# A change to a kernel

A Trainium2 kernel in raw Bass. Each change is traced through the code before it is run; then its result is given, and at the end why.

## The inputs

From the reference program:

~~~python
kernel_name = 'mk_gnn_preln_d2_gnn_r8_d3d61d'
~~~

The reference program's inputs, by name, type and shape:

~~~text
x: float32 [1250, 1024]
src: int32 [20000]
dst: int32 [20000]
edge_weight: float32 [20000]
L0_gnn_wenc: float32 [500, 1024]
L0_gnn_benc: float32 [500]
L0_gnn_wdec: float32 [1024, 500]
L0_gnn_bdec: float32 [1024]
L0_gnn_conv_weight: float32 [500, 500]
L0_gnn_lin_weight: float32 [500, 500]
L1_gnn_W: float32 [1024, 1024]
L1_gnn_b: float32 [1024]
~~~

## The kernel

This version passes the check below. Parts that the changes do not touch are left out, as marked.

~~~python
from contextlib import ExitStack
import concourse.bass as bass
from concourse import mybir
ALU = mybir.AluOpType
ACT = mybir.ActivationFunctionType
AX = mybir.AxisListType.X
F32 = mybir.dt.float32
F32R = mybir.dt.float32r
F16 = mybir.dt.float16
BF16 = mybir.dt.bfloat16
I32 = mybir.dt.int32
U32 = mybir.dt.uint32
U8 = mybir.dt.uint8
NODES, D, F, EDGES = 1250, 1024, 500, 20000
P = 128
T = 10
KD = D // P
KF = 4
FP = KF * P
B = 2 * P
NB = 5
S = 500
NS = 3
W = 25
NW = NODES // W
WS = S // W
WC = W * T
SUB = 5
SD = W // SUB
KC = SD * T
ROWS = NODES // SD
EP = 125
RG = ROWS // EP
ALIGN = 16
ROW = 128
HC = EDGES // ALIGN // EP
CH = EDGES // EP
RING = 3
UNITS = 6
STG = 4
PIECE = 5
XBANKS = 6
LATE = 2
XRING = 6
WPARTS = 2
LAG = 2
SIGS = 4
FIRST = 6
AHEAD = 3
OPEN = 4.0
PAIR = 2
IDLE = (20, 4, 4, 4, 2)
EARLY = [(0, 0, k) for k in range(3)] + [(1, 0, k) for k in range(3)] + [(0, 1, 0), (0, 1, 1), (0, 0, 3), (0, 1, 2), (0, 1, 3)]
EARLY += [(0, 0, 4), (0, 1, 4), (0, 0, 5), (0, 1, 5), (0, 0, 6), (0, 1, 6), (1, 0, 3), (0, 0, 7), (0, 1, 7), (1, 0, 4), (1, 0, 5), (1, 0, 6), (1, 0, 7)]
HSCALE = 1024.0
DEGREES = ((0,), (1, 2), (3,), (4, 5), (6,), (7, 8), (9,), (), (), ())
BY_DMA = 3
XSCALE = 1024.0
UNIT_SCALE = 2.0 ** -7
MAGIC = 12582912.0
HALF_EXP = 14
EXP_MASK = 0x7F800000
EXP_ONE = 1 << 23
LEAST = 2.0 ** -40
SUMS = 4.0
Z_BOUND = 32.0 * HSCALE * SUMS
EPS = 1e-5
KEY, SLO, W1, W2 = range(4)
NODESP = P * T
HK = KD // 2
LEFTS = 4
ZCOLS = 2 * P * NB
PRODUCTS = (
    ((0, 1), 0, (0, 0)),
    ((0, 0), 1, (0, 0)),
    ((0, 0), 1, (1, 0)),
    ((1, 0), 1, (1, 1)),
    ((0, 1), 1, (0, 1)),
    ((0, 0), 2, (1, 1)),
    ((1, 1), 2, (1, 0)),
)
NP = len(PRODUCTS)
HALVED = [("o", NP - 2, NB - 1), ("o", NP - 1, NB - 1)]
FINAL = {out: p for p, (_, _, out) in enumerate(PRODUCTS)}
CHAIN = {p: max([q for q in range(p) if PRODUCTS[q][1] == PRODUCTS[p][1]], default=None) for p in range(NP)}
LEFT_SUMS = {2: ((0, 0), (1, 0), (0, 0)), 4: ((0, 1), (0, 1), (0, 0)), 5: ((0, 0), (1, 1), (0, 0))}
RIGHTS = (
# ... lines 88 to 95 left out
NK = len(RIGHTS) - 2
RIGHT_AT = ((1, 2), (1, 13), (13, 14), (24, 24), (None, 25), (None, 34), (None, 36))
TRADES = ((0, 2), (1, None), (2, 3), (None, 4), (3, None), (4, 5), (None, 6))
def tile_rows(t):
    return min(P, NODES - P * t)
def feat_rows(f):
    return min(P, F - P * f)
def block_cols(b):
    return min(B, NODES - B * b)
def agg_cols(n):
    return min(S, NODES - S * n)
def by_dma(s):
    return s[0] == "t" and s[1] >= BY_DMA
def schedule():
    def turn(b):
        return [("t", b, q) for q in range(KD // 2)]
    def statistics(b):
        return [("stats", 2 * b), ("stats", 2 * b + 1), ("var", 2 * b, 2 * b + 2), ("scale", 2 * b, 2 * b + 2)]
    def norms(b):
        return [("norm", 2 * b), ("norm", 2 * b + 1)]
    def encoder(b):
        return [("e", b, f) for f in range(KF)]
    def lo(*groups):
        return [("lo", *g) for g in groups]
    def mix(*lists):
        return [s for _, _, s in sorted(((j + 0.5) / len(l), i, s) for i, l in enumerate(lists) for j, s in enumerate(l))]
    cut_we = [("cut", "we", k) for k in range(KD)]
    cut_wc = [("cut", "wc", k) for k in range(KF)]
    cut_wl = [("cut", "wl", k) for k in range(KF)]
    opening = [("swl", 0, f) for f in range(KF)]
    t0, t1, e = turn(0), turn(1), encoder(0)
    first, second, third = statistics(0), statistics(1), statistics(2)
    steps = [("idents",)] + first[:3] + [("stats0", 2)] + first[3:] + [("starts",), second[0], norms(0)[0], second[1], norms(0)[1], second[2], ("pads",)]
    steps += cut_we[:3] + t0[:2] + lo(t0[0]) + [t0[2]] + lo(t0[1]) + [t0[3]] + lo(t0[2], t0[3]) + cut_we[3:]
    steps += [second[3]] + norms(1)
    steps += [third[0], e[0], e[1], t1[0], ("spread",), ("parts",)] + lo(e[0]) + [third[1], t1[1], third[2]] + t1[2:] + norms(2)[:1] + lo(t1[0])
    steps += [third[3]] + lo(e[1], t1[1], t1[2], t1[3]) + [e[2], ("weights",), ("fields",)] + lo(e[2]) + [("load", "wc"), e[3]] + norms(2)[1:]
    dense = []
    def both(block):
        return [p for g in block for p in (g, ("lo", *g))]
    third, fourth, fifth = statistics(2), statistics(3), statistics(4)
    beside = {
        (1, 0): turn(2)[:2] + fourth[1:3] + turn(2)[2:], (1, 1): fourth[3:], (1, 2): [("norm", 6)] + fifth[:1], (1, 3): [("norm", 7), ("split", 6), ("turn", 6)],
        (2, 0): [("split", 7), ("turn", 7)] + fifth[1:], (2, 1): [("size", "wc")], (2, 2): both(turn(3)) + [("norm", 8)],
        (2, 3): [("norm", 9), ("split", 8), ("turn", 8), ("spread", "wc")],
        (3, 0): [("split", 9), ("turn", 9), ("limits", "scale")], (3, 1): cut_wc[:1], (3, 2): both(turn(4)), (3, 3): cut_wc[1:2],
        (4, 0): cut_wc[2:3], (4, 1): cut_wc[3:],
    }
    for b in range(1, NB):
        for f in range(KF):
            dense += [("e", b, f)] + ([fourth[0], ("edges",)] if (b, f) == (1, 0) else []) + beside.get((b, f), [])
    dense += [("load", "wl")] + [("g", t) for t in range(4)] + mix(cut_wl, [("g", t) for t in range(4, T)]) + opening[:2]
    for k, s in enumerate([("g", 2), ("g", 4), ("g", 6), ("g", 8)]):
        i = dense.index(s) + 1
        dense[i:i] = [("size", "w1", k)] + [("load", "w1", k + 2)]
    i = dense.index(("g", 0)) + 1
    dense[i:i] = [("load", "w1", k) for k in range(2)]
    def due(w):
        return w + OPEN * (NW - w) / NW
    stream = [(0, ("hot", 0)), (0, ("hot", 1))]
    for w in range(NW):
        stream += [(due(w), ("win", w))]
        j = w - WS - STG
        if j >= 0 and j % 3 == 0 and j // 3 < WS // PIECE:
            stream += [(due(w), ("piece", j // 3))]
        if w + 2 < NW:
            stream += [(due(w), ("hot", w + 2))]
    begin = dense.index(("edges",)) + 1
    total, spent, late = sum(s[0] in ("e", "g", "swl") for s in dense[begin:]), 0, [e[3]]
    for i, s in enumerate(dense + [("end",)]):
# ... lines 166 to 183 left out
    for n in range(NS):
# ... lines 185 to 188 left out
        for k in range(T):
# ... lines 190 to 202 left out
            if n == 1 and k in (1, 2, 3, 4):
                steps += [("size", "w1", KD - 5 + k)] + [("load", "w1", KD - 3 + k)] * (k < 3)
            if n and sums and (n, k) != (1, 0):
                steps += [("rowsum", sums.pop(0))]
# ... lines 207 to 243 left out
def build(nc, x, edge_rows, heads_dst, nat_src, nat_dst, nat_w,
          wenc, benc, wdec, wconv, wlin, w1, b1, out):
    adj = nc.dram_tensor("adj_scratch", (P, NW, WC), F32).ap()
    rest = nc.dram_tensor("rest_scratch", (P, T, NODES), F16).ap()
    row = nc.dram_tensor("row_scratch", (T, P), F32).ap()
    kept = nc.dram_tensor("right_scratch", (NK, P, 2, HK, D // 2), F16).ap()
    bound_row = nc.dram_tensor("bound_scratch", (P, 2), F32).ap()
    STEPS = schedule()
    banks_of, before_in_bank, accs, frees, his, last, turns = {}, {}, {}, {}, {}, {}, {}
    def bank_for(g, first, n):
        i = turns.get((first, n), 0)
        turns[first, n] = i + 1
        banks_of[g] = first + i % n
        before_in_bank[g] = last.get(banks_of[g])
        last[banks_of[g]] = g
    dense = (0, XBANKS)
    for s in STEPS:
# ... lines 261 to 264 left out
        if s[0] == "swl":
            bank_for(("s", s[1], s[2]), *dense)
        elif s[0] in ("t", "e", "g", "z") or s == ("spread", "wc"):
            if not by_dma(s):
                bank_for(s, *dense)
# ... lines 270 to 276 left out
        elif s[0] == "p":
            for i in range(2):
                bank_for((*s, i), *dense)
        if s[0] in ("t", "e", "g", "z", "s", "p", "o", "edges") or s == ("spread", "wc"):
            parts = 2 if s in HALVED else {"s": KF, "p": 2}.get(s[0])
            for g in [s] if parts is None else [(*s, i) for i in range(parts)]:
# ... lines 283 to 290 left out
        elif s == ("limits", "scale"):
            frees["spread", "wc"] = len(frees)
    nth = {(p, b): p * NB + b for p in range(NP) for b in range(NB)}
    sums = {s: i + 1 for i, s in enumerate([s for s in STEPS if s[0] in ("fold", "sum")])}
# ... lines 295 to 297 left out
    with ExitStack() as ctx:
        base = (nc.sbuf_base + 31) // 32 * 32
        def at(name, shape, dt, off):
            n = 1
            for s in shape[1:]:
                n *= s
            assert base + off + n * (1 if dt == U8 else 2 if dt in (F16, BF16) else 4) <= nc.sbuf_usable_end, name
            return nc.alloc_sbuf_tensor_at(name, shape, dt, offset=base + off)
        def sem(name):
            return ctx.enter_context(nc.semaphore(name))
        top = [0]
        def small(name, shape, dt):
            n = 1
            for s in shape[1:]:
                n *= s
            off = top[0]
            top[0] += (n * (2 if dt in (F16, BF16) else 4) + 31) // 32 * 32
            return at(name, shape, dt, off)
# ... lines 316 to 363 left out
        R_HT = (top[0] + 31) // 32 * 32
        R_C = R_HT + 40000
        R_H0T = R_HT + 4 * KD * ZCOLS + 4 * 8192 + 64
        R_STG = R_H0T + 32768
        R_RAW = R_STG + 4000 + SIGS * B * 4
        R_G = R_RAW + 20000
        R_OX = R_G + 40960
        R_X = R_OX + (RING * SUB * (256 + 2 * (1 + WPARTS) * KC) + 31) // 32 * 32
        R_END = max(R_X + 4 * 4096, R_OX + 2 * T * NODESP)
        assert R_C + 32768 <= R_H0T and base + R_END <= nc.sbuf_usable_end, (base + R_END, nc.sbuf_usable_end)
        hT = [at(f"hT{i}", [P, KF, NODES], F32R, R_HT + 20000 * i) for i in range(2)]
        cnt = at("cnt", [P, T, NODESP], F16, R_C)
        h0T = [[at(f"h0T{b}{i}", [P, KD, B], F32R, R_H0T + 16384 * b + 8192 * i) for i in range(2)] for b in range(2)]
        stage = at("stage", [P, STG, WC], F32, R_STG)
        sig = at("sig", [P, SIGS, B], F32, R_STG + 4000)
        counted = at("counted", [P, NODES], F16, R_STG + 4000)
        o_src = at("o_src", [128, RING, SUB, 128], BF16, R_OX)
        o_key = at("o_key", [128, RING, SUB, 1 + WPARTS, KC], F16, R_OX + RING * SUB * 256)
        we = [at(f"we{i}", [P, KD, F], F32R, R_G + 16000 * i) for i in range(2)]
        h0 = [at(f"h0_{i}", [P, D], F32, R_X + 4096 * i if i < 4 else R_G + 32768 + 4096 * (i - 4)) for i in range(XRING)]
        edges = at("edges", [EP, RG, 3, ROW], I32, R_RAW)
        er = [at(f"er{i}", [EP, RG, ROW], F32, R_RAW + 3072 + 1024 * i) for i in range(4)]
        fld = at("fld", [EP, 2, RG, ROW], BF16, R_RAW + 3072 + 1024 * 5)
        weights = at("weights", [EP, WPARTS, RG, ROW], F16, R_RAW + 3072 + 1024 * 6)
        heads_i = at("heads_i", [EP, HC], I32, R_RAW + 10752)
        heads = at("heads", [EP, HC], F32, R_RAW + 10880)
        firsts = at("firsts", [EP, ROWS], F16, R_RAW + 11008)
        x16 = [at(f"x16_{i}", [P, 2, D], F16, R_RAW + 11776 + 4096 * i) for i in range(2)]
        h16T = at("h16T", [P, 2, KD, B], F16, R_RAW)
        before = at("before", [EP, HC, ROWS], F16, R_C)
        ew_raw = at("ew_raw", [EP, CH], F32, R_RAW + 11776 + 4096)
        wc_raw = at("wc_raw", [P, KF, F], F32, R_C + 2 * T * NODESP)
        w1_tile = [at(f"w1_tile{i}", [P, D], F32, R_C + 2 * T * NODESP + 4096 * i) for i in range(2)]
        assert R_C + 2 * T * NODESP + 8192 <= R_H0T
        assert R_C + 2 * T * NODESP + 4 * KF * F <= R_H0T
        wc_abs = at("wc_abs", [P, KF, F], U8, R_RAW + 8192)
        wc = [at(f"wc{i}", [P, KF, F], F32R, R_X + 8000 * i) for i in range(2)]
        g_ = [at(f"g{i}", [P, T, FP], F16, R_G + 2 * T * FP * i) for i in range(2)]
        wl = [at(f"wl{i}", [P, KF, F], F32R, R_H0T + 8000 * i) for i in range(2)]
        units = [at(f"unit{i}", [P, UNITS, S], F16, R_H0T + 16384 + 8000 * i) for i in range(2)]
        gen_i = [at(f"gen_i{i}", [EP, CH], I32, R_H0T + 16384 + 640 * i) for i in range(2)]
        gen = [at(f"gen{i}", [EP, CH], F32, R_H0T + 16384 + 640 * (2 + i)) for i in range(13)]
        gen16 = at("gen16", [EP, CH], BF16, R_H0T + 16384 + 640 * 15)
        gen_src = [at(f"gen_src{i}", [EP, 128], BF16, R_OX + 256 * i) for i in range(4)]
        gen_key = at("gen_key", [EP, WC], BF16, R_OX + 1024)
        rest16 = [at(f"rest16_{i}", [P, WC], F16, R_STG + 2016 + 512 * i) for i in range(2)]
        weighted = at("weighted", [P, NODES], F16, R_STG)
        raw = at("raw", [P, WS, T, W], F32, R_RAW)
        a2 = at("a2", [P, T, NODESP], F16, R_OX)
        st = hT
        wd = [at("wd_hi", [P, KF, D], F32R, R_C + 16384), at("wd_lo", [P, KF, D], F32R, R_C)]
        x1_at = [4096 * i for i in range(4)] + [R_RAW - R_H0T + 3616 + 4096 * i for i in range(4)] + [R_RAW - R_H0T - 480, 16384]
        x1 = [at(f"x1_{t}", [P, D], F32, R_H0T + o) for t, o in enumerate(x1_at)]
        relu1 = at("relu1", [P, 2, D], F32, R_H0T + 20480)
        b1_bc = at("b1_bc", [P, D], F32, R_H0T + 29696)
        bt = at("bt", [P, D], F32, R_H0T + 33792)
        assert R_H0T + 58368 <= R_G
        h1 = [at("h1_hi", [P, T, D], F16, R_G), at("h1_lo", [P, T, D], F16, R_G + 20480)]
        zs = at("zs", [P, KD, ZCOLS], F32, R_HT)
        right_at = R_HT + 4 * KD * ZCOLS
        both = [at(f"right{i}", [P, 2, HK, D // 2], F16, right_at + 16384 * i) for i in range(2)]
        right = [[both[i][:, j, :, :] for j in range(2)] for i in range(2)]
        second, whole = [[at(f"{n}{i}", [P, HK, D // 2], F32, right_at + 16384 * i + 8192 * j) for i in range(2)]
                        for j, n in enumerate(("second", "whole"))]
        left_at = R_H0T + 20480
        left = [at(f"left{j}", [P, LEFTS, HK, P], F16, left_at + 1024 * LEFTS * j) for j in range(2)]
        assert right_at + 32768 <= R_H0T and left_at + 2048 * LEFTS <= R_RAW - 480
        z_scale, w1_scale = [o_scales[:, i:i + 1].bitcast(F32) for i in range(2)]
        cut_of = {
            "we": (at("we_raw", [P, KD, F], F32, R_G + 16000), we),
            "wc": (wc_raw, wc),
            "wl": (at("wl_raw", [P, KF, F], F32, R_H0T + 8000), wl),
            "wd": (at("wd_raw", [P, KF, D], F32, R_G + 4 * T * FP), wd),
        }
        scale_of = [scales[:, i:i + 1].bitcast(F32) for i in range(2)]
        bank = [ctx.enter_context(nc.psum_tensor(f"bank{i}", [128, 512], F32)) for i in range(8)]
        wbank = bank[XBANKS:]
        heads_in = sem("heads_in")
        heads_ready = sem("heads_ready")
        before_ready = sem("before_ready")
        rows_in = sem("rows_in")
        benc_in = sem("benc_in")
        b1_in = sem("b1_in")
        x_in = [sem(f"x_in{t}") for t in range(T)]
        cut_in = {n: sem(f"{n}_in") for n in ("wc", "wl", "wd")}
        we_in = [sem(f"we_in{i}") for i in range(2)]
        w1_in = [sem(f"w1_in{i}") for i in range(len(RIGHTS))]
        kept_out = [sem(f"kept_out{i}") for i in range(NK)]
        kept_in = {p: sem(f"kept_in{p}") for p in range(2, NP)}
        zs_ready = sem("zs_ready")
        pad_ready = sem("pad_ready")
        summed = sem("summed")
        ew_in = sem("ew_in")
        ew_sized = sem("ew_sized")
        ew_spread = sem("ew_spread")
        ew_scale_ready = sem("ew_scale_ready")
        weights_hi = sem("weights_hi")
        g_pad = sem("g_pad")
        sizes_ready = sem("sizes_ready")
        scales_ready = sem("scales_ready")
        w1_tile_in = [sem(f"w1_tile_in{i}") for i in range(2)]
        w1_sized = sem("w1_sized")
        bounds_ready = sem("bounds_ready")
        bounds_out = sem("bounds_out")
        bounds_in = sem("bounds_in")
        o_scales_ready = sem("o_scales_ready")
        left_hi = sem("left_hi")
        left_ready = sem("left_ready")
        mixed = sem("mixed")
        right_hi = sem("right_hi")
        right_ready = sem("right_ready")
        raw_in = [sem(f"raw_in{n}") for n in range(NS)]
        raw_again = sem("raw_again")
        xb_in = [sem(f"xb_in{t}") for t in range(T)]
        stage_out = [sem(f"stage_out{i}") for i in range(STG)]
        out_done = sem("out_done")
        iotas = sem("iotas")
        idents = sem("idents")
        vec = sem("vec")
        blank = sem("blank")
        loops_in = sem("loops_in")
        flipped = sem("flipped")
        starts_acc = sem("starts_acc")
        starts_ready = sem("starts_ready")
        fields_ready = sem("fields_ready")
# ... lines 489 to 501 left out
        cut_hi = sem("cut_hi")
        cut_ready = {n: sem(f"{n}_ready") for n in ("we", "wc", "wl", "wd")}
        sig_ready = sem("sig_ready")
        mv_ready = sem("mv_ready")
# ... lines 506 to 515 left out
        split_ready = sem("split_ready")
        turned = {t: sem(f"turned{t}") for t in range(2 * BY_DMA, T)}
        wl_used = sem("wl_used")
        unit_hi = sem("unit_hi")
# ... lines 520 to 543 left out
        def acc_done(eng, g):
            eng.wait_ge(acc_ready, accs[g] + 1)
        def hi_done(eng, g):
            eng.wait_ge(hi_ready, his[g] + 1)
        def read_done(eng, g):
            if g[0] == "z":
                eng.wait_ge(zs_ready, KD * g[1] + g[2] + 1)
            else:
                eng.wait_ge(bank_free, frees[g] + 1)
        def cut_done(eng, name, k):
            eng.wait_ge(cut_ready[name], k + 1)
        def cut_lo(eng, ops, s):
            raw_w, parts = cut_of[s[1]]
            eng.wait_ge(cut_hi, cuts[s] + 1)
            if s[1] == "wl":
                ops.scalar_tensor_tensor(parts[1][:, s[2], :], raw_w[:, s[2], :], agg_scales[:, 0:1], parts[0][:, s[2], :].bitcast(F32),
                                         ALU.mult, ALU.subtract).then_inc(cut_ready[s[1]], 1)
                return
            ops.tensor_tensor(parts[1][:, s[2], :], raw_w[:, s[2], :], parts[0][:, s[2], :].bitcast(F32),
                              ALU.subtract).then_inc(cut_ready[s[1]], 1)
        def loaded(eng, name, k):
            eng.wait_ge(we_in[k * 2 // KD] if name == "we" else cut_in[name], 16)
        def side(b, place):
            t, h = place
            return zs[:, HK * h:HK * (h + 1), P * (2 * b + t):P * (2 * b + t + 1)]
        def slot_of(i):
            return (i + 1) % 2
        def halves(s):
            if s in HALVED:
                return [((*s, i), slice(256 * i, 256 * (i + 1))) for i in range(2)]
            return [(s, slice(0, 512))]
        def left_free(eng, p, b):
            i = nth[p, b] - LEFTS
            if i >= 0:
                acc_done(eng, halves(("o", i // NB, i % NB))[-1][0])
        @block.sync
        def _(sp):
            def rows(a, t):
                return a[P * t:P * t + tile_rows(t), :]
            def load_raw(n, done):
                sp.dma_start(raw[:, 0:agg_cols(n) // W, :, :].rearrange("p w s d -> p w (s d)"),
                             adj[:, WS * n:WS * n + agg_cols(n) // W, :]).then_inc(done, 16)
            sp.dma_start(heads_i[:], heads_dst).then_inc(heads_in, 16)
            for t in range(XRING):
                sp.dma_start(h0[t][0:tile_rows(t), :], rows(x, t)).then_inc(x_in[t], 16)
                if t == 1:
                    sp.dma_start(ew_raw[:], nat_w).then_inc(ew_in, 16)
                    sp.dma_start(benc_c[:], benc).then_inc(benc_in, 16)
                if t == 3:
# ... lines 593 to 595 left out
            for s in STEPS:
# ... lines 597 to 600 left out
                elif s[0] == "general":
# ... lines 602 to 613 left out
                    sp.wait_ge(stage_ready, NW)
                elif s[0] == "turn":
                    t = s[1]
                    b, j = divmod(t, 2)
                    sp.wait_ge(split_ready, t - 2 * BY_DMA + 1)
                    if b > BY_DMA:
                        hi_done(sp, ("t", b - 1, KD // 2 - 1))
                        read_done(sp, ("t", b - 1, KD // 2 - 1))
                    else:
                        acc_done(sp, ("edges",))
                    for i in range(2):
                        sp.dma_start(h16T[:, i, :, P * j:P * (j + 1)], x16[t % 2][:, i, :], transpose=True).then_inc(turned[t], 16)
                elif s[0] == "t" and s[2] == KD // 2 - 1 and not by_dma(s):
                    acc_done(sp, s)
                    for t in range(2 * s[1] + XRING, min(2 * s[1] + XRING + 2, T)):
                        sp.dma_start(h0[t % XRING][0:tile_rows(t), :], rows(x, t)).then_inc(x_in[t], 16)
                elif s[:2] == ("load", "w1") and len(s) > 2:
                    k = s[2]
                    if k < 2:
                        cut_done(sp, "wc", KF - 1)
                    else:
                        sp.wait_ge(w1_sized, k - 1)
                    sp.dma_start(w1_tile[k % 2][:], w1[P * k:P * (k + 1), :]).then_inc(w1_tile_in[k % 2], 16)
                elif s[0] == "bounds":
# ... lines 638 to 640 left out
                    sp.dma_start(all_sizes[:].rearrange("p q i -> p (q i)"),
                                 bound_row.rearrange("q i -> (q i)").unsqueeze(0).broadcast_to([P, 2 * P])).then_inc(bounds_in, 16)
                elif s == ("load", "wc"):
                    sp.dma_start(cut_of["wc"][0][:], wconv.rearrange("(k p) f -> p k f", p=P)).then_inc(cut_in["wc"], 16)
                elif s == ("load", "wl"):
                    acc_done(sp, ("e", NB - 1, KF - 1))
                    sp.dma_start(cut_of["wl"][0][:], wlin.rearrange("(k p) f -> p k f", p=P)).then_inc(cut_in["wl"], 16)
                elif s == ("load", "w1"):
                    def fourth(h):
                        return w1[512 * h[0]:512 * (h[0] + 1), 512 * h[1]:512 * (h[1] + 1)].rearrange("(k p) f -> p k f", p=P)
                    def bring(i):
                        _, first, minus = RIGHTS[i]
                        sp.dma_start(whole[slot_of(i)][:], fourth(first)).then_inc(w1_in[i], 16)
                        if minus and minus != "before":
                            sp.dma_start(second[slot_of(i)][:], fourth(minus)).then_inc(w1_in[i], 16)
                    acc_done(sp, ("p", T - 1, 1))
                    for i in range(2):
                        bring(i)
                elif s[0] == "trade":
                    for i, j in TRADES:
                        if i is not None:
                            sp.wait_ge(right_ready, HK * (i + 1))
                            sp.dma_start(kept[i], both[slot_of(i)][:]).then_inc(kept_out[i], 16)
                        if j is not None:
                            sp.wait_ge(kept_out[j - 2], 16)
                            bring(j)
                elif s[0] == "fetch":
                    p = s[1]
                    acc_done(sp, halves(("o", p - 2, NB - 1))[-1][0])
                    sp.dma_start(both[p % 2][:], kept[made[p]]).then_inc(kept_in[p], 16)
                elif s[0] == "piece":
                    ws = slice(PIECE * s[1], PIECE * (s[1] + 1))
# ... lines 673 to 690 left out
                elif s[0] == "flip":
                    k = s[1]
                    if k == 0:
                        sp.wait_ge(stage_ready, NW)
                        acc_done(sp, ("g", T - 1))
                        sp.wait_ge(blank, 1)
                    sp.wait_ge(loops_in, k + 1)
                    sp.dma_start(a2[:, :, P * k:P * (k + 1)], cnt[:, k, :], transpose=True).then_inc(flipped, 16)
# ... lines 699 to 730 left out
            sp.wait_ge(out_done, 16 * (2 * T + len(HALVED)))
        @block.gpsimd
        def _(pool):
            def iota(o, pattern, first, step):
                nc.gpsimd.iota(o, pattern, base=first, channel_multiplier=step,
                               allow_small_or_imprecise_dtypes=True).then_inc(iotas, 1)
            iota(lane[:], [[1, 128]], 0, 0)
            iota(pcol[:], [[0, 1]], 0, 1)
            iota(firsts[:], [[SD, ROWS]], 0, 0)
            nc.gpsimd.memset(mv[:], 1.0).then_inc(iotas, 1)
            iota(wbase[:], [[-SD * EP, RG]], 0, -SD)
            iota(iota_s[:], [[1, 128]], 0, 0)
            iota(iota_k[:], [[1, WC]], 1, 0)
            nc.gpsimd.memset(epsc[:], EPS).then_inc(iotas, 1)
            nc.gpsimd.memset(ones[:], 1.0).then_inc(iotas, 1)
            nc.gpsimd.memset(half16[:], 0.5).then_inc(iotas, 1)
            nc.gpsimd.memset(minus_half[:], -0.5).then_inc(iotas, 1)
            pool.wait_ge(iotas, 11)
            for s in STEPS:
                if s == ("g", 0):
                    acc_done(pool, ("e", NB - 1, KF - 1))
                    for i in range(2):
                        nc.gpsimd.memset(g_[i][:, :, F:FP], 0.0).then_inc(g_pad, 1)
                elif s[0] == "starts":
                    pool.wait_ge(starts_ready, 1)
                    for j in range(RG):
                        nc.gpsimd.indirect_dma_start(edges[:, j, :, :].rearrange("p f e -> p (f e)"), None, edge_rows,
                                                     bass.IndirectOffsetOnAxis(ap=start[:, j:j + 1], axis=0)).then_inc(rows_in, 16)
                elif s[0] == "pads":
                    pool.wait_ge(rstd_ready, 2)
                    nc.gpsimd.memset(hT[0][96:128, KF - 1, :].bitcast(F32), 1.0).then_inc(bias_rows, 1)
                    nc.gpsimd.memset(hT[1][96:128, KF - 1, :].bitcast(F32), 0.0).then_inc(bias_rows, 1)
                    pool.wait_ge(bias_rows, 2)
                    nc.gpsimd.memset(cnt[:, :, NODES:NODESP], 0.0).then_inc(blank, 1)
                elif s[0] == "var":
                    t0, t1 = s[1:]
                    pool.wait_ge(var_ready, t0 // 2 + 1)
                    nc.gpsimd.tensor_tensor(std[:, t0:t1], dis[:, t0:t1], minus_half[:, 0:t1 - t0], ALU.pow).then_inc(power_ready, 1)
                    if t0:
                        y, q, var = std[:, t0:t1], dsq[:, t0:t1], dis[:, t0:t1]
                        done = 5 * (t0 // 2 - 1)
                        pool.wait_ge(power_ready, t0 // 2 + 1)
                        nc.gpsimd.tensor_tensor(q, y, y, ALU.mult).then_inc(newton, 1)
                        pool.wait_ge(newton, done + 1)
                        nc.gpsimd.tensor_tensor(q, q, var, ALU.mult).then_inc(newton, 1)
                        nc.gpsimd.tensor_scalar(nbias[:, t0:t1], mv[:, t0:t1, 0], -1.0, None, ALU.mult).then_inc(newton, 1)
                        pool.wait_ge(newton, done + 2)
                        times = XSCALE if t0 >= 2 * BY_DMA else 1.0
                        nc.gpsimd.tensor_scalar(q, q, -0.5 * times, 1.5 * times, ALU.mult, ALU.add).then_inc(newton, 1)
                        pool.wait_ge(newton, done + 4)
                        nc.gpsimd.tensor_tensor(rstd[:, t0:t1], q, y, ALU.mult).then_inc(newton, 1)
                        pool.wait_ge(newton, done + 5)
                        nc.gpsimd.tensor_tensor(nbias[:, t0:t1], nbias[:, t0:t1], rstd[:, t0:t1], ALU.mult).then_inc(rstd_ready, 1)
                elif s[0] == "general":
                    pool.wait_ge(missed_ready, 1)
                    m = pool.value_load(missed[0:1, 0:1], min_val=0, max_val=1)
                    with pool.If(m != 0):
                        pool.wait_ge(stage_ready, NW)
                        nc.gpsimd.memset(dacc[:], 0.0).then_inc(gen_deg, 1)
                        with pool.Fori(0, NW) as w:
                            pool.wait_ge(gen_deg, w + 1)
                            pool.wait_ge(gen_stage, 3 * w + 3)
                            nc.gpsimd.tensor_tensor(dacc[:], dacc[:], stage[:, 1, :], ALU.add).then_inc(gen_deg, 1)
                        pool.wait_ge(gen_deg, NW + 1)
                    pool.wait_ge(stage_ready, NW)
                elif s == ("load", "w1"):
                    acc_done(pool, ("p", T - 1, 1))
                    nc.gpsimd.memset(zs[:, :, NODES:ZCOLS], 0.0).then_inc(pad_ready, 1)
                elif s[0] == "z" and s[2] == 0:
                    b = s[1]
                    m = pool.value_load(missed[0:1, 0:1], min_val=0, max_val=1)
                    with pool.If(m != 0):
                        acc_done(pool, ("z", b - 1, KD - 1) if b else ("p", T - 1, 1))
                        pool.wait_ge(rest_sums, 1)
                        nc.gpsimd.dma_start(a2_rest[:, :, 0:block_cols(b)], rest[:, :, B * b:B * b + block_cols(b)]).then_inc(rest_again, 16)
                        pool.wait_ge(rest_again, 16 * (b + 1))
                    pool.wait_ge(stage_ready, NW)
                elif s[0] == "share":
                    t = s[1]
                    n = tile_rows(t)
                    pool.wait_ge(bt_ready, t + 1)
                    pool.wait_ge(h1_ready, T)
                    nc.gpsimd.tensor_tensor(x1[t][0:n, :], x1[t][0:n, :], bt[0:n, :], ALU.add).then_inc(xo_ready, 1)
        @block.scalar
        def _(act):
            act.wait_ge(iotas, 11)
            nc.scalar.activation(csum[:, 0:1], epsc[:], ACT.Sigmoid)
            act.wait_ge(heads_in, 16)
            nc.scalar.activation(heads[:], heads_i[:], ACT.Copy, bias=-0.5, scale=-1.0).then_inc(heads_ready, 1)
            act.wait_ge(heads_ready, 1)
            for c in range(HC):
                ins = nc.scalar.activation(before[:, c, :], firsts[:], ACT.Sign, bias=heads[:, c:c + 1])
            ins.then_inc(before_ready, 1)
            act.wait_ge(ew_in, 16)
            nc.scalar.activation(ew_raw[:], ew_raw[:], ACT.Abs, accum_out=ew_sizes[:]).then_inc(ew_sized, 1)
            for s in STEPS:
                if s[0] == "norm":
                    t = s[1]
                    n = tile_rows(t)
                    act.wait_ge(rstd_ready, t // 2 + 1)
                    if t >= 2 * BY_DMA:
                        if t >= 2 * BY_DMA + 2:
                            act.wait_ge(turned[t - 2], 32)
                        elif t == 2 * BY_DMA + 1:
                            act.wait_ge(ew_sized, 1)
                        nc.scalar.activation(x16[t % 2][0:n, 0, :], h0[t % XRING][0:n, :], ACT.Relu, bias=nbias[0:n, t:t + 1],
                                             scale=rstd[0:n, t:t + 1])
                    nc.scalar.activation(h0[t % XRING][0:n, :], h0[t % XRING][0:n, :], ACT.Relu, bias=nbias[0:n, t:t + 1],
                                         scale=rstd[0:n, t:t + 1]).then_inc(relu_ready, 1)
                elif s[0] == "roots1":
                    t = s[1]
                    n = tile_rows(t)
                    act.wait_ge(mv_ready, T + t + 1)
                    nc.scalar.activation(std[0:n, t:t + 1], mv[0:n, t:t + 1, 1], ACT.Sqrt, bias=epsc[0:n, :]).then_inc(std_ready, 1)
                elif s[:2] == ("size", "w1"):
                    k = s[2]
                    act.wait_ge(w1_tile_in[k % 2], 16 * (k // 2 + 1))
                    nc.scalar.activation(w1_tile[k % 2][:], w1_tile[k % 2][:], ACT.Abs, accum_out=w1_sizes[:, k:k + 1]).then_inc(w1_sized, 1)
                elif s == ("size", "wc"):
                    loaded(act, "wc", 0)
                    nc.scalar.activation(wc_abs[:], wc_raw[:], ACT.Abs, accum_out=sizes[:]).then_inc(sizes_ready, 1)
                elif s[0] == "degree":
                    k = s[1]
                    act.wait_ge(cnt_ready, NW)
                    read_done(act, ("e", NB - 1, KF - 1))
                    if k:
                        act.wait_ge(deg_parts, k)
                    nc.scalar.activation(counted[:], cnt[:, k, 0:NODES], ACT.Copy, accum_out=deg[:, k:k + 1]).then_inc(deg_parts, 1)
                elif s[0] == "degrees":
                    act.wait_ge(deg_sums, 1)
                    nc.scalar.activation(dsq[:], deg[:], ACT.Sqrt).then_inc(dsq_ready, 1)
                elif s[0] == "cut":
# ... lines 863 to 868 left out
                    if s[1] == "wd":
                        act.wait_ge(rows_summed, T)
                        act.wait_ge(flipped, 16 * T)
                    if s[1] == "wc":
                        act.wait_ge(split_ready, T - 2 * BY_DMA)
                    nc.scalar.copy(parts[0][:, s[2], :], raw_w[:, s[2], :]).then_inc(cut_hi, 1)
                elif s[0] == "t":
# ... lines 876 to 879 left out
                    if by_dma(s):
                        for t in (2 * b, 2 * b + 1):
                            act.wait_ge(turned[t], 32)
                        nc.scalar.copy(h0T[b % 2][0][:, 2 * q:2 * q + 2, 0:n], h16T[:, 0, 2 * q:2 * q + 2, 0:n]).then_inc(hi_ready, 1)
                        continue
# ... lines 885 to 887 left out
                elif s[0] == "e":
# ... lines 889 to 894 left out
                    if (b, f) == (0, KF - 1):
                        act.wait_ge(bias_rows, 2)
                    unscale = 1.0 / XSCALE if b >= BY_DMA else 1.0
                    nc.scalar.activation(hT[0][0:m, f, B * b:B * b + n], bank[banks_of[s]][0:m, 0:n], ACT.Sigmoid,
                                         bias=benc_c[0:m, f:f + 1], scale=unscale)
# ... lines 900 to 929 left out
                elif s[0] == "general":
                    act.wait_ge(missed_ready, 1)
                    m = act.value_load(missed[0:1, 0:1], min_val=0, max_val=1)
                    with act.If(m != 0):
# ... lines 934 to 936 left out
                        with act.Fori(0, NW) as w:
                            act.wait_ge(gen_used, CH * w + CH + 1)
                            act.wait_ge(gen_deg, w + 1)
                            nc.scalar.copy(stage[:, 0, :], wbank[0][:, WC:2 * WC]).then_inc(gen_stage, 1)
# ... lines 941 to 1020 left out
        def _(dve):
            chain = [0]
            v = nc.vector
            def link(ins):
                chain[0] += 1
                ins.then_inc(vec, 1)
                dve.wait_ge(vec, chain[0])
            def divide(o, tmp, a, n):
                link(v.tensor_scalar(tmp, a, 1.0 / n, -(n - 1) / (2.0 * n), ALU.mult, ALU.add))
                link(v.tensor_scalar(o, tmp, MAGIC, MAGIC, ALU.add, ALU.subtract))
            def statistics(t, src, n, rows, parts=(0, 1)):
                for i in parts:
                    if n > 1 and i == 0:
                        dve.wait_ge(mv_ready, n - 1)
                    ins = v.bn_stats(stats[0:rows, t % 2, i, :], src[:, 512 * i:512 * (i + 1)])
                if parts == (0,):
                    return
                link(ins)
                v.bn_aggr(mv[0:rows, t, :], stats[0:rows, t % 2, :, :].rearrange("p a b -> p (a b)")).then_inc(mv_ready, 1)
            def norm1(t):
                n = tile_rows(t)
                dve.wait_ge(mv_ready, T + t + 1)
                dve.wait_ge(std_ready, t + 1)
                r, m = rstd[0:n, t:t + 1], nbias[0:n, t:t + 1]
                link(v.reciprocal(r, std[0:n, t:t + 1]))
                link(v.tensor_tensor(r, r, dis_s[0:n, t:t + 1], ALU.mult))
                v.scalar_tensor_tensor(m, mv[0:n, t, 0:1], -1.0, r, ALU.mult, ALU.mult).then_inc(rstd_ready, 1)
# ... lines 1048 to 1050 left out
            for s in STEPS:
# ... lines 1052 to 1104 left out
                    dve.wait_ge(weights_hi, 1)
                    v.scalar_tensor_tensor(weights[:, 1, :, :], wt, scale_of[1][0:EP, :], weights[:, 0, :, :], ALU.mult, ALU.subtract).then_inc(fields_ready, 1)
                elif s[0] == "missed":
                    dve.wait_ge(cols_ready, 1)
                    v.tensor_scalar(missed[:], wbank[0][0:1, 2 * ROWS:2 * ROWS + 1], float(EDGES), None, ALU.is_lt).then_inc(missed_ready, 1)
                elif s[0] == "hot":
                    w = s[1]
                    if w >= RING:
                        dve.wait_ge(pair_used, w - RING + 1)
                    r = w % RING
                    ws = slice(SUB * w, SUB * (w + 1))
                    lanes = iota_s[:].rearrange("p (c i) -> p c i", i=2).unsqueeze(1).broadcast_to([128, SUB, 64, 2])
                    places = iota_k[:, 0:KC].rearrange("p (c i) -> p c i", i=2).unsqueeze(1).broadcast_to([128, SUB, KC // 2, 2])
                    key = o_key[:, r, :, 0, :].rearrange("p w (c i) -> p w c i", i=2)
                    v.tensor_tensor(key, places, kkey[:, ws, :].unsqueeze(2).broadcast_to([128, SUB, KC // 2, 2]),
                                    ALU.is_equal).then_inc(key_ready, 1)
                    v.tensor_tensor(o_src[:, r, :, :].rearrange("p w (c i) -> p w c i", i=2), lanes,
                                    skey[:, ws, :].unsqueeze(2).broadcast_to([128, SUB, 64, 2]), ALU.is_equal)
                    dve.wait_ge(key_ready, w + 1)
                    shape = [128, SUB, WPARTS, KC // 2, 2]
                    v.tensor_tensor(o_key[:, r, :, 1:, :].rearrange("p w n (c i) -> p w n c i", i=2), key.unsqueeze(2).broadcast_to(shape),
                                    wq[:, ws, :, :].unsqueeze(3).broadcast_to(shape), ALU.mult).then_inc(pair_ready, 1)
                elif s[0] == "split":
                    t = s[1]
                    n = tile_rows(t)
                    dve.wait_ge(relu_ready, t + 1)
                    if t >= 2 * BY_DMA + 2:
                        dve.wait_ge(turned[t - 2], 32)
                    v.tensor_tensor(x16[t % 2][0:n, 1, :], h0[t % XRING][0:n, :], x16[t % 2][0:n, 0, :],
                                    ALU.subtract).then_inc(split_ready, 1)
                elif s[:2] == ("lo", "t"):
                    s = s[1:]
                    b, q = s[1:]
                    n = block_cols(b)
                    hi_done(dve, s)
                    if by_dma(s):
                        for t in (2 * b, 2 * b + 1):
                            dve.wait_ge(turned[t], 32)
                        v.tensor_copy(h0T[b % 2][1][:, 2 * q:2 * q + 2, 0:n], h16T[:, 1, 2 * q:2 * q + 2, 0:n]).then_inc(bank_free, 1)
                        continue
                    v.tensor_tensor(h0T[b % 2][1][:, 2 * q:2 * q + 2, 0:n],
                                    bank[banks_of[s]][:, 0:2 * B].rearrange("p (k n) -> p k n", k=2)[:, :, 0:n],
                                    h0T[b % 2][0][:, 2 * q:2 * q + 2, 0:n].bitcast(F32), ALU.subtract).then_inc(bank_free, 1)
                elif s[:2] == ("lo", "e"):
                    b, f = s[2:]
                    m, n = feat_rows(f), block_cols(b)
                    dve.wait_ge(sig_ready, b * KF + f + 1)
                    v.tensor_tensor(hT[1][0:m, f, B * b:B * b + n], sig[0:m, (b * KF + f) % SIGS, 0:n],
                                    hT[0][0:m, f, B * b:B * b + n].bitcast(F32), ALU.subtract).then_inc(bank_free, 1)
                elif s[:2] == ("lo", "g"):
                    s = s[1:]
                    t = s[1]
                    n = tile_rows(t)
                    hi_done(dve, s)
                    v.scalar_tensor_tensor(g_[1][0:n, t, 0:F], bank[banks_of[s]][0:n, 0:F], scale_of[0][0:n, :], g_[0][0:n, t, 0:F],
                                           ALU.mult, ALU.subtract).then_inc(bank_free, 1)
                elif s == ("limits", "scale"):
                    g = ("spread", "wc")
                    acc_done(dve, g)
                    v.tensor_reduce(limits[:, 0:1], bank[banks_of[g]][:, 0:P], AX, ALU.max).then_inc(bank_free, 1)
# ... lines 1165 to 1173 left out
                elif s[0] == "general":
                    dve.wait_ge(missed_ready, 1)
                    m = dve.value_load(missed[0:1, 0:1], min_val=0, max_val=1)
                    with dve.If(m != 0):
# ... lines 1178 to 1180 left out
                        def glink(ins):
                            n[0] += 1
                            ins.then_inc(gen_fields, 1)
                            dve.wait_ge(gen_fields, n[0])
# ... lines 1185 to 1200 left out
                        def keyed(m_, rel, hi_, width):
                            v.tensor_scalar(a, rel, 0.0, None, ALU.is_ge).then_inc(gen_fields, 1)
                            dve.wait_ge(gen_fields, m_ + 1)
                            v.scalar_tensor_tensor(a, rel, float(width), a, ALU.is_lt, ALU.mult).then_inc(gen_fields, 1)
                            dve.wait_ge(gen_fields, m_ + 2)
                            v.scalar_tensor_tensor(d_, hi_, float(width), rel, ALU.mult, ALU.add).then_inc(gen_fields, 1)
                            dve.wait_ge(gen_fields, m_ + 3)
                            v.scalar_tensor_tensor(key, d_, 1.0, a, ALU.add, ALU.mult).then_inc(gen_fields, 1)
                        at_c = lambda t, c: t[:, bass.ds(c, 1)]
                        with dve.Fori(0, NW) as w:
                            keyed(w * 5 + n0, c_, shi, W)
                            with dve.Fori(0, CH) as c:
                                dve.wait_ge(gen_used, w * CH + c + 1)
                                dve.wait_ge(gen_fields, w * 5 + n0 + 4)
                                v.tensor_scalar(gen_src[0][:], iota_s[0:EP, :], at_c(slo, c), None, ALU.is_equal)
                                for o, part in zip(gen_src[1:], (w1_, w2_, w3_)):
                                    v.tensor_scalar(o[:], iota_s[0:EP, :], at_c(slo, c), at_c(part, c), ALU.is_equal, ALU.mult)
                                v.tensor_scalar(gen_key[:], iota_k[0:EP, :], at_c(key, c), None,
                                                ALU.is_equal).then_inc(gen_pair, 1)
                            dve.wait_ge(gen_pair, w * CH + CH)
                            v.tensor_scalar(c_, c_, float(-W), None, ALU.add).then_inc(gen_fields, 1)
                            dve.wait_ge(gen_fields, w * 5 + n0 + 5)
                        dve.wait_ge(gen_used, NW * CH + 1)
                        n1 = n0 + 5 * NW
                        v.tensor_scalar(a, df, 1.0 / P, -(P - 1) / (2.0 * P), ALU.mult, ALU.add).then_inc(gen_fields, 1)
# ... lines 1226 to 1232 left out
                        with dve.Fori(0, NW) as w:
                            keyed(w * 5 + n1 + 4, c_, shi, W)
                            with dve.Fori(0, CH) as c:
                                dve.wait_ge(gen_used, w * CH + c + NW * CH + 1)
                                dve.wait_ge(gen_fields, w * 5 + n1 + 8)
                                v.tensor_scalar(gen_src[0][:], iota_s[0:EP, :], at_c(slo, c), None, ALU.is_equal)
                                v.tensor_scalar(gen_key[:], iota_k[0:EP, :], at_c(key, c), None,
                                                ALU.is_equal).then_inc(gen_pair, 1)
                            dve.wait_ge(gen_pair, w * CH + NW * CH + CH)
                            v.tensor_scalar(c_, c_, float(-W), None, ALU.add).then_inc(gen_fields, 1)
                            dve.wait_ge(gen_fields, w * 5 + n1 + 9)
                            dve.wait_ge(gen_used, w * CH + NW * CH + CH + 1)
                            v.tensor_copy(rest16[0][:], wbank[0][:, 0:WC]).then_inc(gen_rest, 1)
                            dve.wait_ge(gen_rest, w * 2 + 1)
                            v.tensor_tensor(rest16[1][:], wbank[0][:, 0:WC], rest16[0][:], ALU.subtract).then_inc(gen_rest, 1)
                            dve.wait_ge(gen_out, w * 16 + NW * 16 + 16)
                        dve.wait_ge(gen_used, 2 * NW * CH + 1)
                    dve.wait_ge(missed_ready, 1)
                elif s[0] == "unit":
# ... lines 1252 to 1395 left out
        def _(pe):
            def take(g):
                if before_in_bank[g] is not None:
                    read_done(pe, before_in_bank[g])
                elif banks_of[g] >= XBANKS:
                    pe.wait_ge(stage_ready, NW)
                return bank[banks_of[g]]
            def product(o, lhs, rhs, first, last):
                pe.matmul(o, lhs[0], rhs[0], start=first, stop=False, skip_group_check=True)
                pe.matmul(o, lhs[0], rhs[1], start=False, stop=False, skip_group_check=True)
                return pe.matmul(o, lhs[1], rhs[0], start=False, stop=last, skip_group_check=True)
# ... lines 1407 to 1471 left out
            def idle(n):
                for i in range(n):
                    pe.matmul(bank[XBANKS - 1][:, 0:WC], iota_s[:], iota_k[:], start=(i == 0), stop=(i == n - 1), skip_group_check=True)
# ... lines 1475 to 1487 left out
            def run(steps, parts):
                for s in steps:
                    if s == ("spread", "wc"):
                        pe.wait_ge(sizes_ready, 1)
                        pe.matmul(take(s)[:, 0:P], sizes[:].broadcast_to([P, P]), ident[:], start=True, stop=True,
# ... lines 1493 to 1571 left out
                    elif s[0] == "g":
# ... lines 1573 to 1576 left out
                        for k in range(KF):
                            cut_done(pe, "wc", k)
                            r = feat_rows(k)
                            ins = product(o, [hT[i][0:r, k, P * t:P * t + n] for i in range(2)],
                                          [wc[i][0:r, k, :] for i in range(2)], k == 0, k == KF - 1)
                        ins.then_inc(acc_ready, 1)
                    elif s[0] == "swl":
# ... lines 1584 to 1630 left out
            with pe.If(m != 0):
                def pair(k, first):
                    pe.wait_ge(gen_pair, k + 1)
                    key, o = gen_key[:], wbank[0]
                    pe.matmul(o[:, 0:WC], gen_src[0][:], key, start=first, stop=False, skip_group_check=True)
                    for part in gen_src[1:]:
                        ins = pe.matmul(o[:, WC:2 * WC], part[:], key, start=False, stop=False, skip_group_check=True)
                    ins.then_inc(gen_used, 1)
                def counted(k, first):
                    pe.wait_ge(gen_pair, k + NW * CH + 1)
                    pe.matmul(wbank[0][:, 0:WC], gen_src[0][:], gen_key[:], start=first, stop=False,
                              skip_group_check=True).then_inc(gen_used, 1)
                pe.wait_ge(stage_ready, NW)
                with pe.Fori(0, NW) as w:
                    pe.wait_ge(gen_deg, w + 1)
                    pair(w * CH, True)
                    with pe.Fori(1, CH) as c:
                        pair(w * CH + c, False)
                pe.wait_ge(gen_stage, 3 * NW)
                with pe.Fori(0, NW) as w:
                    counted(w * CH, True)
                    with pe.Fori(1, CH) as c:
                        counted(w * CH + c, False)
                pe.wait_ge(gen_rest, 2 * NW)
                run(STEPS[general + 1:], (0, 1))
def kernel(**inputs):
# ... lines 1657 to 1660 left out
    def rows(v, pad):
        v = np.concatenate([v, np.full(ROW + ALIGN, pad, v.dtype)]).view(np.int32)
        return np.lib.stride_tricks.sliding_window_view(v, ROW)[0:EDGES + ALIGN:ALIGN]
    def natural(v):
        return np.ascontiguousarray(v.reshape(EP, CH))
    def padded(v):
        return np.ascontiguousarray(np.concatenate([v, np.zeros((FP - len(v), *v.shape[1:]), v.dtype)]))
# ... lines 1668 to 1679 left out
    args = [nc.dram_tensor(n, v.shape, mybir.dt.from_np(v.dtype), kind="ExternalInput").ap() for n, v in arrays.items()]
    out = nc.dram_tensor("out", (NODES, D), F32, kind="ExternalOutput").ap()
# ... lines 1682 to 1685 left out
~~~

## The check

Each version is built for the chip and then run in the instruction-level simulator with its race detector on. The run must end, and the outputs must be finite and agree with the reference within bounds. A version can fail by a data race, a semaphore race, a deadlock, NaN or inf, wrong values, a read of memory that it has not written, or a refusal by the build. The simulator fills memory that was never written with NaN and refuses most reads of bytes that still belong to an earlier tile.

## Change 1, to the kernel above

~~~diff
--- before.py
+++ after.py
@@ -54,7 +54,7 @@
 EARLY += [(0, 0, 4), (0, 1, 4), (0, 0, 5), (0, 1, 5), (0, 0, 6), (0, 1, 6), (1, 0, 3), (0, 0, 7), (0, 1, 7), (1, 0, 4), (1, 0, 5), (1, 0, 6), (1, 0, 7)]
 HSCALE = 1024.0
 DEGREES = ((0,), (1, 2), (3,), (4, 5), (6,), (7, 8), (9,), (), (), ())
-BY_DMA = 3
+BY_DMA = 4
 XSCALE = 1024.0
 UNIT_SCALE = 2.0 ** -7
 MAGIC = 12582912.0
@@ -135,8 +135,8 @@
         return [p for g in block for p in (g, ("lo", *g))]
     third, fourth, fifth = statistics(2), statistics(3), statistics(4)
     beside = {
-        (1, 0): turn(2)[:2] + fourth[1:3] + turn(2)[2:], (1, 1): fourth[3:], (1, 2): [("norm", 6)] + fifth[:1], (1, 3): [("norm", 7), ("split", 6), ("turn", 6)],
-        (2, 0): [("split", 7), ("turn", 7)] + fifth[1:], (2, 1): [("size", "wc")], (2, 2): both(turn(3)) + [("norm", 8)],
+        (1, 0): turn(2)[:2] + fourth[1:3] + turn(2)[2:], (1, 1): fourth[3:], (1, 2): [("norm", 6)] + fifth[:1], (1, 3): [("norm", 7)],
+        (2, 0): turn(3)[:2] + fifth[1:] + turn(3)[2:], (2, 1): [("size", "wc")], (2, 2): [("norm", 8)],
         (2, 3): [("norm", 9), ("split", 8), ("turn", 8), ("spread", "wc")],
         (3, 0): [("split", 9), ("turn", 9), ("limits", "scale")], (3, 1): cut_wc[:1], (3, 2): both(turn(4)), (3, 3): cut_wc[1:2],
         (4, 0): cut_wc[2:3], (4, 1): cut_wc[3:],
~~~

### Trace

1. Hunks in order.
- `BY_DMA = 4`: block 3 (tiles 6, 7) leaves the DMA-transpose path. It touches `by_dma`, `turned`, `times`, `unscale`, `x16`, `h16T`, the `split_ready` counts, the PSUM banks of `("t",3,q)` and the wait before `cut wc`.
- `beside[(1,3)]` loses `split 6` and `turn 6`. `(2,0)` swaps `split 7`/`turn 7` for `turn(3)` around `fifth[1:]`. `(2,2)` loses `both(turn(3))`.

2. Semaphores. `turned` now covers `range(8, 10)`, and `split` runs for t=8, 9. Sync waits `split_ready >= t - 8 + 1`, so 1 then 2. In `norm` and `split`, `t >= 2 * BY_DMA + 2` means t >= 10, which never occurs, so `turned[6]` and `turned[7]` are never looked up. `cut wc` waits `split_ready, T - 2 * BY_DMA` = 2, exactly the number of splits.

3. Scale. `times = XSCALE if t0 >= 2 * BY_DMA` gives 1 for `var 6` and 1024 for `var 8`. `unscale` uses `b >= BY_DMA`, so block 3 gets 1 and block 4 gets 1/1024. These two agree.

4. Input slots. Tile 6 is in `h0[0]`, tile 7 in `h0[1]`, tile 8 in `h0[2]`, tile 9 in `h0[3]`. Sync's branch for `("t",3,3)` is now taken, and its inner range is `range(12, 10)`, empty. Tiles 8 and 9 still load after `("t",1,3)`. Norms 6 and 7 precede `turn(3)` in the list.

5. Does `wc` overwrite `h0` while PE still transposes block 3? `wc` spans R_X to R_X+16000, covering `h0[0..3]`. Scalar handles `("t",3,q)` before `cut_wc` at (3,1); its wait on PE is in lines 885-887, left out. Tiles 8 and 9 are covered by `act.wait_ge(split_ready, 2)`. Nothing printed contradicts the order.

6. `h0T[1]` for block 3 follows the four `e(1,f)`; `turn(3)` comes after `e(2,0)`, mirroring `turn(2)` after `e(1,0)`. The low parts of `t(3,q)` must come from the left-out merge loop, as those of `t(2,q)` do. The guard and that loop are left out and are not judged.

7. `h16T` is first written by `turn 8`. The test `b > BY_DMA` is 4 > 4, false, so the branch taken is `acc_done(sp, ("edges",))`. There is no earlier `h16T` reader, because block 3 no longer uses it. The bytes underneath (`edges`, `er`, `fld`) belong to the edge phase, and this is the guard the first DMA block had before.

8. `x16_1` and `ew_raw` share R_RAW+15872. `t == 2 * BY_DMA + 1` is t=9, which uses `x16_1`, so `act.wait_ge(ew_sized, 1)` sits on the right tile.

9. Who writes all the bytes that `turn 9` reads? The source is `x16[t % 2][:, i, :]`, all 128 partitions and 1024 columns. The writers are `x16[t % 2][0:n, 0, :]` in `norm` and `x16[t % 2][0:n, 1, :]` in `split`, with n = `tile_rows(9)` = 1250 - 1152 = 98. Formerly tile 7 filled all 128 rows of `x16_1` first, so rows 98 to 127 held stale finite values. Now tile 9 is its only tile. `ew_raw` covers partitions 0 to 124 but only 640 of the 4096 bytes. `firsts` ends at R_RAW+11508, and `raw` is loaded much later. Rows 98 to 127 from byte 640 on, including the whole of part 1, have no printed writer before the DMA. The transpose therefore reads never-written memory on every schedule.

10. Do those values reach an output? Transposed rows 98 to 127 become `h16T` columns 226 to 255. Both copies take `0:n` with n = `block_cols(4)` = 226, so the NaN is not consumed later. Output values would stay right; the fault is the read by the DMA itself. `x16_0` is full, since tile 8 has 128 rows.

11. Other dense steps: `stats 9`, `var` and `scale` at (2,0) precede `norm 8` at (2,2), and splits 8 and 9 keep their places. The Pool `var` counts `5 * (t0 // 2 - 1)` do not involve `BY_DMA`.

12. Weighing: semaphores, scales and slots adapt cleanly. The certain fault is the first `turn 9` transpose, which reads 30 partitions of `x16_1` that tile 7 used to fill. The doubt is whether the simulator objects to a DMA that merely moves such bytes into unused columns. The forecast is a refusal for a read of never-written memory, with NaN on the way as the other name for it.

Verdict before the run: it reads memory that it has not written, or goes out of bounds (chance of passing: 30 in 100).

### Result

The version read memory that it had not written, or went out of bounds.

~~~text
RuntimeError: Attempt to read data for sbuf tensor x16_1_127 (id: 84) accessed memory that's potentially conflicting with
  - ew_raw_130 (line 305, 
~~~

## Trying a fix

Step 9 found it. The printed message names x16_1_127 (id 84) as the tensor read and ew_raw_130 (line 305, where it is cut) as the conflicting owner: turn 9 reads rows 98 to 127, which tile 9 never fills, and ew_raw still holds 640 bytes of rows up to 124.

~~~diff
--- before.py
+++ after.py
@@ -763,4 +763,6 @@
                     pool.wait_ge(bias_rows, 2)
                     nc.gpsimd.memset(cnt[:, :, NODES:NODESP], 0.0).then_inc(blank, 1)
+                    pool.wait_ge(ew_sized, 1)
+                    nc.gpsimd.memset(x16[1][96:128, :, :], 0.0).then_inc(bias_rows, 1)
                 elif s[0] == "var":
                     t0, t1 = s[1:]
@@ -834,4 +836,5 @@
                         elif t == 2 * BY_DMA + 1:
                             act.wait_ge(ew_sized, 1)
+                            act.wait_ge(bias_rows, 3)
                         nc.scalar.activation(x16[t % 2][0:n, 0, :], h0[t % XRING][0:n, :], ACT.Relu, bias=nbias[0:n, t:t + 1],
                                              scale=rstd[0:n, t:t + 1])
~~~

Pool zeroes rows 96 to 127 of both parts after ew_sized; norm 9 waits for that before rewriting rows 96 and 97. split_ready carries the order to the DMA. The third bias_rows increment follows Pool's wait for 2, so waits for 2 stay safe. No space is added. The chief remaining risk is the left-out merge loop and guards for block 3, which the first fault may have hidden. Chance of passing: 82 in 100.

The patched version failed with a data race.

~~~text
RaceCondition: Serialization hazard (Pool instruction with Q7 core 6 writing SBUF partitions 96-111 then Pool instruction with Q7 core 0 writing SBUF partitions 96-111): the earlier instruction is Pool instruction #29 and engine Pool is only synchronized with Pool instructions through #28 when the current instruction issues; two Q7 cores both reading, or both writing, the same 16 SBUF partitions at the same time can corrupt data and hang the Pool engine (seen on trn2 hardware). Make the Pool engine wait for the earlier instruction's completion before it issues the current one.
Earlier instruction:
I-597 :  PL Memset wait:S[bias_rows]>=2 out=[dt.float16@cnt_98_set+1250:[[12800, 128], [1280, 10], [1, 30]]] mode=Const constant=0  update:S[blank]++1
Current instruction:
[cut]
~~~

### A second try, on top of the first

The refused read no longer shows; the patch fell short by adding a Pool write without its waits. The message's earlier instruction is I-597, Pool #29, the cnt memset over 128 partitions, where core 6 serves partitions 96-111. The current instruction's text is cut, but core 0 writing 96-111 matches the new x16[1][96:128] memset, since cores count from the operand's start partition. Pool was synchronized with itself only through #28: nothing between the two memsets waits for blank. The same slip waits on the other side, where a later Pool operand starting at partition 0 has core 6 or 7 meet the new write. A repair that keeps this Pool memset at partition 96 needs completion waits, or explicit drains, on both sides. Placing the new memset between the wait for 2 and the cnt memset, followed by a wait for 3, supplies both.

~~~diff
--- before.py
+++ after.py
@@ -762,7 +762,8 @@
                     nc.gpsimd.memset(hT[1][96:128, KF - 1, :].bitcast(F32), 0.0).then_inc(bias_rows, 1)
                     pool.wait_ge(bias_rows, 2)
-                    nc.gpsimd.memset(cnt[:, :, NODES:NODESP], 0.0).then_inc(blank, 1)
                     pool.wait_ge(ew_sized, 1)
                     nc.gpsimd.memset(x16[1][96:128, :, :], 0.0).then_inc(bias_rows, 1)
+                    pool.wait_ge(bias_rows, 3)
+                    nc.gpsimd.memset(cnt[:, :, NODES:NODESP], 0.0).then_inc(blank, 1)
                 elif s[0] == "var":
                     t0, t1 = s[1:]
~~~

Both hT memsets finish before the new one issues, and the new one finishes before cnt and every later Pool instruction, so cores 0 and 6 no longer meet on 96-111. Later instructions follow the cnt memset as in the passing version. Scalar raises ew_sized before its steps, so Pool cannot deadlock there. The left-out merge loop and block 3 guards remain the main doubt. Chance of passing: 83 in 100.

The patched version passed the check.

The run confirms that zeroing rows 96 to 127 of `x16_1`, with completion waits on both sides, passes the check; the patched version was not run on a chip. It cures the fault. Pool now waits for `ew_sized` before the `cnt` memset. In `norm`, the `ew_sized` wait for tile 9 is implied by `bias_rows` at 3; no run tested leaving it out.

## Why change 1 failed

The rule, from the check, is that most reads may not touch bytes that were never written or that still belong to another tile. Before the change tile 7, with all 128 rows, protected the full-height DMA of tile 9. `split` takes only rows `0:n`, which `norm` has written, so it is not the reader.

The first try brought a second fault of its own. Two Pool instructions whose operands start at different partitions can put two Q7 cores on the same 16 partitions, and Pool's program order does not hold one core back for another. The Trainium skill's page "GPSIMD Engine Reference" says that consecutive Pool instructions are no barrier between the cores; the message adds that such overlap can corrupt data and hang Pool, as seen on trn2 hardware.

By the code a chip would not be harmed by the first fault: the stray rows become `h16T` columns 226 to 255, and both copies stop at `block_cols(4)` = 226. The zeros therefore satisfy the check and change no output. Not run.

The trace in hindsight. Step 9 decided it. One detail of step 7 is false: `h16T` is 2 * 8 * 256 * 2 = 8192 bytes and ends at R_RAW + 8192, where `fld` starts, so of the three tensors that the step names only `edges` and `er` lie under it. Step 5 is also slightly off: `wc` ends at R_X + 16000, 384 bytes before the end of `h0[3]`, so it covers that slot only in part. The verdict rested on neither. Step 9 put its weight on bytes from 640 on, while the message names the part below; step 8 had the overlap but looked only at the `ew_sized` wait. The result settles the doubt in step 12 for bytes that still belong to `ew_raw`: the check refuses a DMA that only moves them. It does not show what the check does with the bytes from 640 on. Steps 5 and 6 rested on left-out lines; the patched version passed without an edit to those orders. Step 10 holds on recount.

To carry over. When a change takes a tile out of a shared buffer, find which tile filled all its rows: a partial last tile read at full height then exposes whatever lay there before.
